# A change to a kernel

A Trainium2 kernel in raw Bass. Each change is traced through the code before it is run; then its result is given, and at the end why.

## The inputs

From the reference program:

~~~python
kernel_name = 'mk_seq_preln_d1_jaxref_r8_2951e1'
_drawn_inputs = setup_inputs
def setup_inputs(seed: int=0):
    np.random.seed(seed)
    _w = jnp.asarray
    def _L0_attn_setup():
        import jax, jax.numpy as jnp
        import numpy as np
        DIM = 128
        HEADS = 16
        DIM_HEAD = 64
        SCALE = 16.0
        EPS = 1e-05
        def layernorm(x, g):
            mean = jnp.mean(x, axis=-1, keepdims=True)
            var = jnp.var(x, axis=-1, keepdims=True)
            return (x - mean) * jax.lax.rsqrt(var + EPS) * g
        def l2norm(t):
            return t / jnp.maximum(jnp.linalg.norm(t, axis=-1, keepdims=True), 1e-12)
        key = jax.random.key(seed)
        ks = jax.random.split(key, 5)
        inner = HEADS * DIM_HEAD
        x = jax.random.normal(ks[0], (2, 256, DIM), dtype=jnp.float32)
        Wq = jax.random.normal(ks[1], (inner, DIM), dtype=jnp.float32) * 0.02
        Wkv = jax.random.normal(ks[2], (2 * DIM_HEAD, DIM), dtype=jnp.float32) * 0.02
        Wout = jax.random.normal(ks[3], (DIM, inner), dtype=jnp.float32) * 0.02
        g1 = jnp.ones((DIM,), dtype=jnp.float32)
        g2 = jnp.ones((DIM,), dtype=jnp.float32)
        return {'x': x, 'g1': g1, 'Wq': Wq, 'Wkv': Wkv, 'Wout': Wout, 'g2': g2}
    _L0_attn_in = _L0_attn_setup()
    def _L0_ffn_setup():
        import jax, jax.numpy as jnp
        import numpy as np
        import math
        N_EXP = 8
        TOP_K = 2
        CAPACITY_FACTOR = 1.25
        def _capacity(num_tokens):
            cap = math.floor(TOP_K * CAPACITY_FACTOR * num_tokens / N_EXP)
            cap += cap % 2
            return int(cap)
        key = jax.random.key(seed)
        k1, k2, k3, k4 = jax.random.split(key, 4)
        B, C, d = (4, 128, 128)
        x = jax.random.normal(k1, (B, C, d), dtype=jnp.float32)
        w_g = jax.random.normal(k2, (d, N_EXP), dtype=jnp.float32) * 0.02
        c_fc = jax.random.normal(k3, (N_EXP, d, 4 * d), dtype=jnp.float32) * 0.02
        c_proj = jax.random.normal(k4, (N_EXP, 4 * d, d), dtype=jnp.float32) * 0.02
        return {'x': x, 'w_g': w_g, 'c_fc': c_fc, 'c_proj': c_proj}
    _L0_ffn_in = _L0_ffn_setup()
    _d = {'L0_attn_x': _L0_attn_in['x'], 'L0_attn_g1': _L0_attn_in['g1'], 'L0_attn_Wq': _L0_attn_in['Wq'], 'L0_attn_Wkv': _L0_attn_in['Wkv'], 'L0_attn_Wout': _L0_attn_in['Wout'], 'L0_attn_g2': _L0_attn_in['g2'], 'L0_ffn_w_g': _L0_ffn_in['w_g'], 'L0_ffn_c_fc': _L0_ffn_in['c_fc'], 'L0_ffn_c_proj': _L0_ffn_in['c_proj']}
    _x0 = _d['L0_attn_x']
    _d['L0_attn_x'] = jax.random.normal(jax.random.fold_in(jax.random.key(seed), 1), (8, 512, 128), dtype=_x0.dtype)
    del _x0
    return _d
def setup_inputs(seed=0):
    import zlib
    import numpy as np
    out = dict(_drawn_inputs(seed))
    spreads = {'L0_attn_g1': (1.0, 0.2), 'L0_attn_g2': (1.0, 0.2)}
    factors = {}
    for name, (base, spread) in spreads.items():
        noise = np.random.default_rng([zlib.crc32(name.encode()), seed]).standard_normal(out[name].shape)
        drawn = base * np.exp(spread * noise) if base else spread * noise
        out[name] = jnp.asarray(drawn.astype(out[name].dtype))
    for name, factor in factors.items():
        out[name] = (out[name] * factor).astype(out[name].dtype)
    return out
~~~

## The kernel

This version passes the check below. Parts that the changes do not touch are left out, as marked.

~~~python
from contextlib import ExitStack
import numpy as np
import concourse.bass as bass
from concourse import mybir
ALU = mybir.AluOpType
ACT = mybir.ActivationFunctionType
F32 = mybir.dt.float32
BF16 = mybir.dt.bfloat16
F32R = mybir.dt.float32r
U32 = mybir.dt.uint32
I32 = mybir.dt.int32
AX_X = mybir.AxisListType.X
P = 128
TOPK = 2
EPS = 1e-5
SCALE = 16.0
# ... lines 17 to 34 stand in the diff
    B, N, D = x.shape
    NT = N // P
    T = B * N
    HD = wqT.shape[1]
    DH = wkvT.shape[1] // 2
    H = HD // DH
    PAIRS = H // 2
    E = w_g.shape[1]
# ... lines 43 to 47 left out
    GT = 2
# ... lines 49 to 65 left out
    with ExitStack() as ctx:
        def sb(name, shape, dt=F32):
            return ctx.enter_context(nc.sbuf_tensor(name, shape, dt))
        def ps(name, shape, dt=F32):
            return ctx.enter_context(nc.psum_tensor(name, shape, dt))
        def sem(name):
            return ctx.enter_context(nc.semaphore(name))
# ... lines 73 to 76 left out
        wo_sb = sb("wo_sb", [P, PAIRS, D])
# ... lines 78 to 81 left out
        before = sb("before", [P, P], BF16)
# ... lines 83 to 96 left out
        kv_sb = sb("kv_sb", [P, NT, 2 * DH])
# ... lines 98 to 100 left out
        k_two = sb("k_two", [P, NT, 2, DH])
        q_tok = sb("q_tok", [P, NT, HD])
        q_sq = sb("q_sq", [P, 8, N])
        q_ss = sb("q_ss", [P, 2, NT, 8])
        q_tmp = sb("q_tmp", [P, NT, 8])
        minus_half = sb("minus_half", [P, NT])
        q_unit = sb("q_unit", [P, 2, NT, 8])
# ... lines 108 to 117 stand in the diff
        yn = sb("yn", [P, NT, D])
        x1_all = sb("x1_all", [P, B * NT, D])
# ... lines 120 to 124 left out
        rows = sb("rows", [P, NT, TOPK, ROW])
        x1T = sb("x1T", [P, N])
        logits = sb("logits", [P, NT, E])
# ... lines 128 to 151 left out
        y_sb = sb("y_sb", [P, 2, GT, D])
        hT_flat = hT[:].rearrange("p a c n -> p (a c n)")
        wq_in_sb = hT_flat[:, 0:HD]
        wkv_in_sb = hT_flat[:, HD:HD + 2 * DH]
# ... lines 156 to 170 stand in the diff
            "xn_ready", "xnT_ps", "xnT_hi_ready", "xnT_ready", "kv_ps", "kv_out", "q_ps",
# ... lines 172 to 184 stand in the diff
        (xtT_ps, xtT_ready, h_ready, gelu_done, y2_ps, y2_ready, dest_ready) = [sem(n) for n in (
            "xtT_ps", "xtT_ready", "h_ready", "gelu_done", "y2_ps", "y2_ready", "dest_ready")]
        sent = [sem(f"sent{i}") for i in range(2)]
        comb_loaded = [sem(f"comb_loaded{i}") for i in range(4)]
        (comb_sum, out_ready, stored) = [sem(n) for n in ("comb_sum", "out_ready", "stored")]
        block = ctx.enter_context(nc.Block())
        def bank(job):
            return rotating[ORDER.index(job) % 2]
        def past(n):
            return max(n, 0) if isinstance(n, int) else n
# ... lines 195 to 201 left out
        def prob_block(jt, it):
            return {0: it * P, 1: 512 + (it - 1) * P, 2: 1024 + (it - 2) * P, 3: 896}[jt]
# ... lines 204 to 260 left out
        def _(pool):
# ... lines 262 to 276 left out
            def keys_norm(n):
# ... lines 278 to 280 left out
                for a in range(2):
                    last = nc.gpsimd.tensor_tensor(k_two[:, :, a, :], kv_sb[:, :, 0:DH],
# ... lines 283 to 288 left out
            def q_scale(n, half, its):
                pool.wait_ge(q_root, ROOT_STEPS * (2 * n + half + 1))
                for it in its:
                    q = q_tok[:, it, half * 512:half * 512 + 512].rearrange("p (h d) -> p h d", d=DH)
                    nc.gpsimd.tensor_tensor(q, q, q_unit[:, half, it, :].unsqueeze(2).broadcast_to([P, 8, DH]),
                                            ALU.mult).then_inc(q_normed, 1)
            def causal(b, p, s):
                pool.wait_ge(exp_done, 24 * b + 3 * p + s + 1)
                pool.sem_inc(waits_apart, 1)
                for jt, i0, n, c in score_blocks(s):
                    v = probs[:, p % 2, :, 512 * s + c:512 * s + c + P]
# ... lines 300 to 305 stand in the diff
                        pool.wait_ge(slots_ready, b + 1)
                        pool.wait_ge(x1_kept, b + 1)
# ... lines 308 to 315 left out
            pool.dma_start(dispatch_init, pad_rows[:].rearrange("p q r -> p (q r)").unsqueeze(1).broadcast_to(
# ... lines 317 to 319 left out
                q_scale(0, half, range(NT))
            def run(b, has_rows, has_next):
# ... lines 322 to 332 stand in the diff
            run(0, False, True)
            run(1, False, True)
# ... lines 335 to 340 stand in the diff
            pool.wait_ge(init_done, 16)
            def groups(m):
# ... lines 343 to 359 left out
        def _(act):
            def q_copy(n, j):
                half, it = divmod(j, NT)
                act.wait_ge(q_ps, 8 * n + j + 1)
                act.wait_ge(qT_ps, past(8 * n))
                act.wait_ge(q_summed, past(8 * n))
                src = bank(f"q{j}")
                nc.scalar.copy(q_tok[:, it, half * 512:half * 512 + 512], src[:])
                nc.scalar.activation(q_sq[:, j, :], src[:], ACT.Square).then_inc(q_squared, 1)
            def qT_copy(n, p):
                act.wait_ge(qT_ps, 8 * n + p + 1)
# ... lines 371 to 387 stand in the diff
                n = (512, 512, 256)[s]
                c = 512 * s
                slot = (p + s) % 2
                nc.scalar.activation(probs[:, p % 2, :, c:c + n], scores[slot][:, :, 0:n], ACT.Exp,
                                     scale=SCALE).then_inc(exp_done, 1)
# ... lines 393 to 424 stand in the diff
                    g = GROUPS * m + k
                    act.wait_ge(h_ready, g + 1)
                    act.wait_ge(y2_ps, past(g - 1))
# ... lines 428 to 430 left out
        def _(pe):
            def scores_step(b, p, s):
                g = 24 * b + 3 * p + s
                pe.wait_ge(exp_done, past(g - 1))
                if s == 0:
                    pe.wait_ge(qT_ready, 8 * b + p + 1)
                    if p == 0:
                        pe.wait_ge(kT_ready, b + 1)
                slot = scores[(p + s) % 2]
                for jt, i0, n, c in score_blocks(s):
                    for k_part in (kT_hi, kT_lo):
                        for head in range(2):
                            last = nc.tensor.matmul(slot[:, head, c:c + n], k_part[:, jt * P:jt * P + P],
# ... lines 444 to 480 stand in the diff
                return evacuated(before[-1], 0) if before else None
            def transposes_in(tile_of, dst):
                for it in range(NT):
                    last = nc.tensor.transpose(dst[:, it * P:it * P + P], tile_of(it), ident[:])
                return last
            def a_job(n, job, free):
                dst = bank(job)
                if free is not None:
                    pe.wait_ge(*free)
                if job == "xnT":
                    pe.wait_ge(xn_ready, n + 1)
                    transposes_in(lambda it: xn[:, it, :], dst).then_inc(xnT_ps, 1)
                elif job == "kv":
                    pe.wait_ge(xnT_ready, n + 1)
                    for it in range(NT):
                        tile = slice(it * P, it * P + P)
                        nc.tensor.matmul(dst[:, tile], xnT_hi[:, tile], wkv_hi[:], start=True, stop=False)
                        nc.tensor.matmul(dst[:, tile], xnT_hi[:, tile], wkv_lo[:], start=False, stop=False)
                        last = nc.tensor.matmul(dst[:, tile], xnT_lo[:, tile], wkv_hi[:], start=False, stop=True)
                    last.then_inc(kv_ps, 1)
                elif job == "kT":
                    pe.wait_ge(k_normed, n + 1)
                    transposes_in(lambda it: k_two[:, it].rearrange("p a d -> p (a d)"), dst).then_inc(kT_ps, 1)
                elif job.startswith("qT"):
                    p = int(job[2:])
                    pe.wait_ge(q_normed, 8 * n + (4 if p < 4 else 8))
                    transposes_in(lambda it: q_tok[:, it, p * P:p * P + P], dst).then_inc(qT_ps, 1)
                else:
                    half, it = divmod(int(job[1:]), NT)
                    tile, heads = slice(it * P, it * P + P), slice(half * 512, half * 512 + 512)
                    nc.tensor.matmul(dst[:], xnT_hi[:, tile], wq_hi[:, heads], start=True, stop=False)
# ... lines 512 to 544 stand in the diff
            pe.wait_ge(consts_ready, 2)
            for job in FIRST_ORDER:
                if job == "kv":
                    pe.wait_ge(w_split, 2)
                a_job(0, job, first_bank_user(job))
            pe.wait_ge(wo_in, 16)
            pe.wait_ge(wg_in, 16)
            def run(b, has_prev, has_next):
                for p in range(PAIRS):
                    pb, pp = (b, p - 1) if p >= 1 else (b - 1, 7)
                    has_values = p >= 1 or has_prev
                    def jobs(place):
                        if has_next and p in A_JOBS:
                            for job in A_JOBS[p][place]:
                                a_job(b + 1, job, bank_user(job, b, has_prev, has_next))
# ... lines 560 to 605 stand in the diff
                if r == 0:
                    pe.wait_ge(xt_loaded[u], 16 * (m + 1))
                pe.wait_ge(xtT_ready, past(GROUPS * m + k - 1))
                for i in range(GT):
                    last = nc.tensor.transpose(banks[k % 2][:, i * P:i * P + P], xt[u][:, GT * r + i, 0:D], ident[:])
                last.then_inc(xtT_ps, 1)
            def up(m, k):
# ... lines 613 to 618 left out
                for c in range(FC):
                    last = nc.tensor.matmul(h_ps[k % 2][:, c, :], fc_sb[u][:, c * P:c * P + P], xtT[:, k % 2, :],
                                            start=True, stop=True)
                last.then_inc(h_ready, 1)
            def down(m, k):
# ... lines 624 to 627 left out
                for i in range(GT):
                    for c in range(FC):
                        last = nc.tensor.matmul(pv[k % 2][:, i * P:i * P + P], hT[:, k % 2, c, i * P:i * P + P],
# ... lines 631 to 634 left out
            def groups(m):
                first = isinstance(m, int) and m == 0
# ... lines 637 to 651 left out
        def _(dve):
# ... lines 653 to 672 left out
            def moments(src, stats, mv, var, rstd, tmp, step, at, gain=1.0, guard=EPS):
                for it in range(NT):
                    last = v.bn_stats(stats[:, it, :], src[:, it, :])
# ... lines 676 to 678 left out
                for it in range(NT):
                    last = v.bn_aggr(mv[:, it, :], stats[:, it, :])
# ... lines 681 to 685 left out
            def normalise(src, dst, mv, rstd, done):
                for it in range(NT):
                    last = v.tensor_scalar(dst(it), src[:, it, :], mv[:, it, 0:1], rstd[:, it:it + 1],
# ... lines 689 to 695 left out
            def a_job(n, job):
                if job == "xnT":
                    dve.wait_ge(xnT_ps, n + 1)
                    dve.wait_ge(q_ps, past(8 * n))
                    v.tensor_scalar(xnT_hi[:], bank(job)[:], g1_col[:, 0:1], None, ALU.mult).then_inc(xnT_hi_ready, 1)
                    dve.wait_ge(xnT_hi_ready, n + 1)
# ... lines 702 to 715 stand in the diff
                    p = int(job[2:])
                    dve.wait_ge(qT_hi_ready, 8 * n + p + 1)
                    v.tensor_tensor(qT[DH:P, p, 0, :], bank(job)[0:DH, :], qT[0:DH, p, 0, :].bitcast(F32), ALU.subtract)
                    v.tensor_tensor(qT[0:DH, p, 1, :], bank(job)[DH:P, :], qT[DH:P, p, 1, :].bitcast(F32),
                                    ALU.subtract).then_inc(qT_ready, 1)
            def key_sums(n):
                dve.wait_ge(kv_out, n + 1)
                v.tensor_tensor(k_sq[:], kv_sb[:, :, 0:DH], kv_sb[:, :, 0:DH], ALU.mult).then_inc(k_step, 1)
                dve.wait_ge(k_step, 2 * n + 1)
                v.tensor_reduce(k_ss[:], k_sq[:], AX_X, ALU.add).then_inc(k_step, 1)
                dve.wait_ge(k_step, 2 * n + 2)
                v.tensor_scalar(k_ss[:], k_ss[:], TINY_K, None, ALU.max).then_inc(k_guarded, 1)
            def q_sums(n, js):
                for j in js:
                    half, it = divmod(j, NT)
                    dve.wait_ge(q_squared, 8 * n + j + 1)
                    v.tensor_reduce(q_ss[:, half, it, :], q_sq[:, j, :].rearrange("p (h d) -> p h d", d=DH),
                                    AX_X, ALU.add).then_inc(q_summed, 1)
                    if it == NT - 1:
# ... lines 735 to 737 left out
                        dve.wait_ge(q_normed, past(8 * n + NT * (half - 1)))
                        flat = [a.rearrange("p t h -> p (t h)") for a in (q_ss[:, half], q_unit[:, half], q_tmp[:])]
# ... lines 740 to 760 stand in the diff
                dve.wait_ge(x1_kept, past(b))
                normalise(y_tok, lambda it: yn[:, it, :], c_mv, c_rstd, y_normed)
                dve.wait_ge(y_normed, b + 1)
                v.tensor_tensor(yn[:], yn[:], g2_row[:].unsqueeze(1).broadcast_to([P, NT, D]),
                                ALU.mult).then_inc(y_scaled, 1)
                dve.wait_ge(y_scaled, b + 1)
                v.tensor_tensor(yn[:], yn[:], x_res[:], ALU.add).then_inc(x1_ready, 1)
            def x1_moments(b):
                dve.wait_ge(x1_ready, b + 1)
                moments(yn, c_stats, c_mv, c_var, c_rstd, c_tmp, c_step, C_STEPS * b + MOMENT_STEPS)
# ... lines 771 to 782 stand in the diff
                for k in range(TOPK):
                    src = logits if k == 0 else lg_rest
                    v.tensor_reduce(top[:, k, :], src[:], AX_X, ALU.max).then_inc(r_step, 1)
                    dve.wait_ge(r_step, at + 6 * k + 1)
                    v.tensor_tensor(eq[:], src[:], top[:, k, :].unsqueeze(2).broadcast_to([P, NT, E]),
                                    ALU.is_equal).then_inc(r_step, 1)
                    dve.wait_ge(r_step, at + 6 * k + 2)
                    v.tensor_tensor(eq[:], eq[:], e_down[:], ALU.mult).then_inc(r_step, 1)
# ... lines 791 to 793 left out
                    last = v.tensor_tensor(mask[:, :, k, :], e_down[:],
# ... lines 795 to 804 left out
                v.tensor_scalar(den[:], gap_exp[:], 1.0, None, ALU.add).then_inc(r_step, 1)
                dve.wait_ge(r_step, at + 11)
                v.reciprocal(w1[:], den[:]).then_inc(r_step, 1)
                dve.wait_ge(r_step, at + 12)
                v.tensor_tensor(rows[:, :, 1, D], gap_exp[:], w1[:], ALU.mult)
                v.tensor_copy(rows[:, :, 0, D], w1[:])
            def ranks_out(b):
                dve.wait_ge(rank_ps, b + 1)
# ... lines 813 to 825 stand in the diff
                v.tensor_tensor(rank[:].rearrange("p t k e -> p t (k e)"), rank[:].rearrange("p t k e -> p t (k e)"),
                                mask[:].rearrange("p t k e -> p t (k e)"), ALU.mult).then_inc(rank_step, 1)
                dve.wait_ge(rank_step, at + 2)
                dve.wait_ge(rank_out, b + 2)
                v.tensor_tensor(first_sel[:], mask[:, :, 1, :],
                                count[:, 0, :].unsqueeze(1).broadcast_to([P, NT, E]), ALU.mult).then_inc(rank_step, 1)
                dve.wait_ge(rank_step, at + 3)
# ... lines 833 to 845 left out
                v.tensor_scalar(slot_f[:, :, 0], slot_f[:, :, 0], float(E * CAP), None, ALU.add)
                v.tensor_scalar(slot_f[:, :, 1], slot_f[:, :, 1], float(E * CAP + CAP - 1), None, ALU.add).then_inc(rank_step, 1)
                dve.wait_ge(rank_step, at + 7)
                v.tensor_tensor(slot_f[:], slot_f[:], over[:], ALU.add).then_inc(rank_step, 1)
                dve.wait_ge(rank_step, at + 8)
                v.tensor_copy(slot_u[:], slot_f[:]).then_inc(slots_ready, 1)
            v.memset(zero_rows[:], 0.0).then_inc(memset_ready, 1)
# ... lines 853 to 859 stand in the diff
            dve.wait_ge(consts_ready, 2)
# ... lines 861 to 876 left out
            def run(b, has_prev, has_next):
                for p in range(PAIRS):
                    pb, pp = (b, p - 1) if p >= 1 else (b - 1, 7)
                    has_values = p >= 1 or has_prev
                    def jobs(place):
                        if has_next and p in A_JOBS:
                            for job in A_JOBS[p][place]:
# ... lines 884 to 938 stand in the diff
            slots(b)
# ... lines 940 to 952 left out
            def weigh(m, k):
# ... lines 954 to 957 left out
                for i in range(GT):
                    t = GT * r + i
                    last = v.tensor_scalar(y_sb[:, k % 2, i, :], pv[k % 2][:, i * P:i * P + P],
# ... lines 961 to 963 left out
            def groups(m):
                first = isinstance(m, int) and m == 0
# ... lines 966 to 1007 left out
~~~

## The check

Each version is built for the chip and then run in the instruction-level simulator with its race detector on. The run must end, and the outputs must be finite and agree with the reference within bounds. A version can fail by a data race, a semaphore race, a deadlock, NaN or inf, wrong values, a read of memory that it has not written, or a refusal by the build. The simulator fills memory that was never written with NaN and refuses most reads of bytes that still belong to an earlier tile. The race detector takes semaphore waits and drains, with what follows from them, as order. Queue order serves between TensorE's matmuls and transposes, except in the row-tile case below; on another engine it does not order a compute instruction's write after an earlier compute instruction's read, whatever the distance. It also counts as data races, when nothing orders them, two engines on one PSUM bank and 32-partition quadrant, reads included; two matmuls from different row tiles of one tiling mode into one bank and quadrant; and two Pool instructions in which different Q7 cores both read or both write the same 16 partitions, the cores being counted from each operand's start partition. A wait on an engine's compute instruction covers its earlier compute instructions. Most reads of SBUF or PSUM bytes last written under another tensor's name are refused, padding included.

## Change 1, to the kernel above

~~~diff
--- before.py
+++ after.py
@@ -17,18 +17,19 @@
 CAPACITY_FACTOR = 1.25
 A_JOBS = {
     0: [[], [], ["xnT"]],
-    1: [["kv"], ["q0"], ["q1"]],
-    2: [["q2"], ["q3"], ["q4"]],
-    3: [["q5"], ["q6"], ["q7"]],
-    4: [[], ["qT0"], ["qT1"]],
+    1: [["kv"], [], ["q0"]],
+    2: [["q1"], ["q2"], ["q3"]],
+    3: [["q4"], ["q5"], ["q6"]],
+    4: [["q7"], ["qT0"], ["qT1"]],
     5: [["qT2"], ["qT3"], []],
     6: [[], ["qT4"], ["qT5"]],
     7: [["qT6"], ["kT"], ["qT7"]],
 }
-Q_SUMS = {2: [0, 1, 2], 3: [3, 4], 4: [5, 6], 5: [7]}
+Q_SUMS = {2: [0, 1], 3: [2, 3], 4: [4, 5, 6], 5: [7]}
 Q_SCALES = {3: (0, {1: [0], 2: [1]}), 4: (0, {0: [2], 1: [3]}), 5: (1, {1: [0], 2: [1]}), 6: (1, {0: [2], 1: [3]})}
-ORDER = ["oT6", "xnT", "oT7", "kv", "q0", "q1", "q2", "q3", "q4", "oT0", "q5", "q6", "oT1", "q7", "oT2", "qT0", "qT1",
-         "oT3", "qT2", "qT3", "oT4", "x1T", "qT4", "qT5", "oT5", "qT6", "kT", "qT7"]
+ORDER = ["xnT", "y0", "y1", "kv", "q0", "q1", "q2", "q3", "q4", "q5", "q6", "x1T", "q7", "qT0", "qT1",
+         "logits", "qT2", "qT3", "ranks", "qT4", "qT5", "qT6", "kT", "qT7"]
+OF_LAST = ("y0", "y1", "x1T", "logits", "ranks")
 FIRST_ORDER = ["xnT", "kv"] + [f"q{j}" for j in range(8)] + [f"qT{p}" for p in range(7)] + ["kT", "qT7"]
 ROOT_STEPS = 8
 def build(nc, x, g1, wqT, wkvT, woT, g2, w_g, c_fc, c_proj, out):
@@ -108,10 +109,10 @@
         kT_hi = sb("kT_hi", [P, N], F32R)
         kT_lo = sb("kT_lo", [P, N], F32R)
         qT = sb("qT", [P, PAIRS, 2, N], F32R)
-        v_one = sb("v_one", [P, NT, DH + 1])
+        v_ones = sb("v_ones", [P, NT, 3 * DH])
+        sums = sb("sums", [P, 2, N])
+        den_inv = sb("den_inv", [P, N])
         probs = sb("probs", [P, 2, 2, 1280])
-        rsum = sb("rsum", [P, 2, NT])
-        o_tok = sb("o_tok", [P, 2, NT, 2 * DH])
         oT = sb("oT", [P, PAIRS, N])
         x_res = sb("x_res", [P, NT, D])
         y_tok = sb("y_tok", [P, NT, D])
@@ -156,15 +157,13 @@
         scores = [ps(f"scores{i}", [P, 2, 512]) for i in range(2)]
         pv = [ps(f"pv{i}", [P, 512]) for i in range(2)]
         rotating = [ps(f"rotating{i}", [P, 512]) for i in range(2)]
-        pv_v = [t[:, 0:NT * (DH + 1)].rearrange("p (t d) -> p t d", t=NT) for t in pv]
-        y_cols, lg_cols, rank_cols = slice(384, 384 + D), slice(384, 384 + NT * E), slice(384, 384 + (NT + 1) * TOPK * E)
         h_ps = [t[:].rearrange("p a (c n) -> p (a c) n", n=GT * P) for t in scores]
         (wq_in, wkv_in, wo_in, wg_in, g_in, init_done, x_loaded, xres_loaded,
          consts_ready, pool_const, memset_ready) = [sem(n) for n in (
             "wq_in", "wkv_in", "wo_in", "wg_in", "g_in", "init_done", "x_loaded", "xres_loaded",
             "consts_ready", "pool_const", "memset_ready")]
-        (scores_ready, exp_done, masked, pv_ready, o_normed) = [sem(n) for n in (
-            "scores_ready", "exp_done", "masked", "pv_ready", "o_normed")]
+        (scores_ready, exp_done, masked, pv_ready, pv_out, den_ready, o_normed) = [sem(n) for n in (
+            "scores_ready", "exp_done", "masked", "pv_ready", "pv_out", "den_ready", "o_normed")]
         (xn_ready, xnT_ps, xnT_hi_ready, xnT_ready, kv_ps, kv_out, q_ps, q_squared,
          q_summed, q_guarded, q_root, q_normed, k_guarded, k_root, k_normed, kT_ps, kT_hi_ready, kT_ready, qT_ps, qT_hi_ready, qT_ready,
          v_ready, w_hi_ready, w_split) = [sem(n) for n in (
@@ -172,13 +171,13 @@
             "q_squared", "q_summed", "q_guarded", "q_root", "q_normed", "k_guarded", "k_root", "k_normed", "kT_ps",
             "kT_hi_ready", "kT_ready",
             "qT_ps", "qT_hi_ready", "qT_ready", "v_ready", "w_hi_ready", "w_split")]
-        (oT_ps, oT_ready, y_ps, y_copied, y_normed, y_scaled, x1_ready, x1_kept, rows_ready, x1T_ps, x1T_ready, lg_ps,
+        (y_ps, y_copied, y_normed, y_scaled, x1_ready, x1_kept, rows_ready, x1T_ps, x1T_ready, lg_ps,
          lg_ready, gap_ready, gap_exp_ready, mask_ready, rank_ps, rank_out, slots_ready, dispatched) = [sem(n) for n in (
-            "oT_ps", "oT_ready", "y_ps", "y_copied", "y_normed", "y_scaled", "x1_ready", "x1_kept", "rows_ready", "x1T_ps",
+            "y_ps", "y_copied", "y_normed", "y_scaled", "x1_ready", "x1_kept", "rows_ready", "x1T_ps",
             "x1T_ready", "lg_ps", "lg_ready", "gap_ready", "gap_exp_ready", "mask_ready", "rank_ps", "rank_out",
             "slots_ready", "dispatched")]
-        (ln_step, k_step, rs_step, c_step, r_step, rank_step) = [sem(n) for n in (
-            "ln_step", "k_step", "rs_step", "c_step", "r_step", "rank_step")]
+        (ln_step, k_step, c_step, r_step, rank_step) = [sem(n) for n in (
+            "ln_step", "k_step", "c_step", "r_step", "rank_step")]
         waits_apart = sem("waits_apart")
         w_loaded = [sem(f"w_loaded{u}") for u in range(2)]
         xt_loaded = [sem(f"xt_loaded{u}") for u in range(2)]
@@ -300,6 +299,12 @@
                     last = nc.gpsimd.affine_select(out=v, in_=v, compare_op=ALU.is_ge, fill=0.0, base=0,
                                                    pattern=[[0, 2], [1, P]], channel_multiplier=-1)
                 last.then_inc(masked, 1)
+            def divide(b, p, head):
+                pool.wait_ge(den_ready, 16 * b + 2 * p + head + 1)
+                if p == 0 and head == 0:
+                    pool.wait_ge(y_ps, past(2 * b))
+                own = slice(head * DH, head * DH + DH)
+                nc.gpsimd.tensor_tensor(oT[own, p, :], sums[own, head, :], den_inv[own, :], ALU.mult).then_inc(o_normed, 1)
             def dispatch_rows(b, parts):
                 for i in parts:
                     if i == 0:
@@ -322,11 +327,13 @@
                 for p in range(PAIRS):
                     for s in range(3):
                         causal(b, p, s)
+                        if s >= 1 and (p > 0 or not (isinstance(b, int) and b == 0)):
+                            divide(*((b, p - 1) if p > 0 else (b - 1, 7)), s - 1)
                         if has_next and p == 2 and s == 2:
                             keys_norm(b + 1)
                         if has_next and p in Q_SCALES and s in Q_SCALES[p][1]:
                             q_scale(b + 1, Q_SCALES[p][0], Q_SCALES[p][1][s])
-                        if p == 6 and s == 1 and not (isinstance(b, int) and b == 0):
+                        if p == 5 and s == 0 and not (isinstance(b, int) and b == 0):
                             keep_x1(b - 1)
                         if has_rows and 3 * p + s < TOPK * NT:
                             dispatch_rows(b - 2, [3 * p + s])
@@ -335,6 +342,8 @@
             with pool.Fori(2, B - 1) as b:
                 run(b, True, True)
             run(B - 1, True, False)
+            for head in range(2):
+                divide(B - 1, 7, head)
             dispatch_rows(B - 2, range(TOPK * NT))
             keep_x1(B - 1)
             dispatch_rows(B - 1, range(TOPK * NT))
@@ -371,17 +380,39 @@
                 src = bank(f"qT{p}")
                 nc.scalar.copy(qT[0:DH, p, 0, :], src[0:DH, :])
                 nc.scalar.copy(qT[DH:P, p, 1, :], src[DH:P, :]).then_inc(qT_hi_ready, 1)
-            def oT_copy(b, p):
-                act.wait_ge(oT_ps, 8 * b + p + 1)
-                if p == 0:
-                    act.wait_ge(y_ps, past(NT * b))
-                nc.scalar.copy(oT[:, p, :], bank(f"oT{p}")[:]).then_inc(oT_ready, 1)
+            def kv_copy(n):
+                act.wait_ge(kv_ps, n + 1)
+                act.wait_ge(k_normed, past(n))
+                act.wait_ge(v_ready, past(n))
+                nc.scalar.copy(kv_sb[:].rearrange("p t d -> p (t d)"), bank("kv")[:]).then_inc(kv_out, 1)
+            def kT_copy(n):
+                act.wait_ge(kT_ps, n + 1)
+                act.wait_ge(scores_ready, past(24 * n))
+                nc.scalar.copy(kT_hi[:], bank("kT")[:]).then_inc(kT_hi_ready, 1)
+            def y_copy(b, i):
+                act.wait_ge(y_ps, 2 * b + i + 1)
+                nc.scalar.copy(y_tok[:, 2 * i:2 * i + 2, :].rearrange("p t d -> p (t d)"),
+                               bank(f"y{i}")[:, 0:2 * D]).then_inc(y_copied, 1)
+            def values_out(b, p, head):
+                h = 16 * b + 2 * p + head
+                act.wait_ge(pv_ready, h + 1)
+                act.wait_ge(o_normed, past(h - 1))
+                nc.scalar.copy(sums[:, head, :], pv[head][:]).then_inc(pv_out, 1)
+            def x1T_copy(b):
+                act.wait_ge(x1T_ps, b + 1)
+                nc.scalar.copy(x1T[:], bank("x1T")[:]).then_inc(x1T_ready, 1)
+            def a_job(n, job):
+                if job == "kv":
+                    kv_copy(n)
+                elif job == "kT":
+                    kT_copy(n)
+                elif job.startswith("qT"):
+                    qT_copy(n, int(job[2:]))
+                elif job.startswith("q"):
+                    q_copy(n, int(job[1:]))
             def jobs(n, p, place):
                 for job in A_JOBS[p][place] if p in A_JOBS else []:
-                    if job.startswith("qT"):
-                        qT_copy(n, int(job[2:]))
-                    elif job.startswith("q"):
-                        q_copy(n, int(job[1:]))
+                    a_job(n, job)
             def exp(b, p, s):
                 act.wait_ge(scores_ready, 24 * b + 3 * p + s + 1)
                 act.wait_ge(pv_ready, past(16 * b + 2 * (p - 1)))
@@ -393,32 +424,39 @@
             def gap_exponential(b):
                 act.wait_ge(gap_ready, b + 1)
                 nc.scalar.activation(gap_exp[:], gap[:], ACT.Exp).then_inc(gap_exp_ready, 1)
-            for j in range(8):
-                q_copy(0, j)
-            for p in range(PAIRS):
-                qT_copy(0, p)
+            for job in FIRST_ORDER:
+                a_job(0, job)
             def run(b, has_prev, has_next):
                 for p in range(PAIRS):
+                    pb, pp = (b, p - 1) if p >= 1 else (b - 1, 7)
+                    has_values = p >= 1 or has_prev
                     exp(b, p, 0)
+                    if p == 1 and has_prev:
+                        y_copy(b - 1, 0)
                     exp(b, p, 1)
-                    if p < 2 and has_prev:
-                        oT_copy(b - 1, p + 6)
-                    if p >= 3:
-                        oT_copy(b, 0 if p == 3 else p - 2)
+                    if p == 1 and has_prev:
+                        y_copy(b - 1, 1)
+                    if has_values:
+                        values_out(pb, pp, 0)
+                    if p == 4 and has_prev:
+                        x1T_copy(b - 1)
                     if has_next:
                         jobs(b + 1, p, 0)
                     exp(b, p, 2)
                     if has_next:
                         jobs(b + 1, p, 1)
-                    if p == 3:
-                        oT_copy(b, 1)
+                    if has_values:
+                        values_out(pb, pp, 1)
                     if has_next:
                         jobs(b + 1, p, 2)
-                    if p == 6 and has_prev:
+                    if p == 5 and has_prev:
                         gap_exponential(b - 1)
             batches(act, run)
-            oT_copy(B - 1, 6)
-            oT_copy(B - 1, 7)
+            for head in range(2):
+                values_out(B - 1, 7, head)
+            for i in range(2):
+                y_copy(B - 1, i)
+            x1T_copy(B - 1)
             gap_exponential(B - 1)
             def groups(m):
                 for k in range(GROUPS):
@@ -444,37 +482,32 @@
                                                     qT[:, p, head, i0:i0 + n], start=(k_part is kT_hi),
                                                     stop=(k_part is kT_lo))
                 last.then_inc(scores_ready, 1)
-            def values(b, p, head, extra=None):
-                h = 16 * b + 2 * p + head
-                pe.wait_ge(o_normed, past(h - 1))
-                if extra is not None:
-                    extra()
+            def values(b, p, head):
+                pe.wait_ge(pv_out, past(16 * b + 2 * p + head - 1))
                 pe.wait_ge(masked, 24 * b + 3 * p + 3)
                 if p == 0:
                     pe.wait_ge(v_ready, b + 1)
-                for it in range(NT):
-                    for jt in range(it + 1):
-                        c = prob_block(jt, it)
-                        last = nc.tensor.matmul(pv_v[head][:, it, :], probs[:, p % 2, head, c:c + P],
-                                                v_one[:, jt, :], start=(jt == 0), stop=(jt == it))
+                sides = slice(DH, 3 * DH) if head == 0 else slice(0, 2 * DH)
+                for jt in range(NT):
+                    c = prob_block(jt, jt)
+                    n = N - jt * P
+                    last = nc.tensor.matmul(pv[head][:, jt * P:N], v_ones[:, jt, sides],
+                                            probs[:, p % 2, head, c:c + n], start=(jt == 0), stop=(jt == NT - 1))
                 last.then_inc(pv_ready, 1)
             def evacuated(job, n):
-                for name, done in (("oT", oT_ready), ("qT", qT_ready), ("x1T", x1T_ready), ("xnT", xnT_ready),
-                                   ("kv", kv_out), ("kT", kT_ready), ("q", q_squared)):
+                for name, done, per_batch in (
+                        ("qT", qT_ready, 8), ("q", q_squared, 8), ("y", y_copied, 2), ("x1T", x1T_ready, 1),
+                        ("xnT", xnT_ready, 1), ("kv", kv_out, 1), ("kT", kT_ready, 1), ("logits", lg_ready, 1),
+                        ("ranks", rank_out, 1)):
                     if job.startswith(name):
-                        of_eight = name in ("oT", "qT", "q")
-                        return done, (8 * n + int(job[len(name):]) + 1 if of_eight else n + 1)
-            def batch_of(job, b):
-                return b - 1 if job in ("oT6", "oT7", "x1T") else b if job.startswith("oT") else b + 1
+                        i = int(job[len(name):]) if per_batch > 1 else 0
+                        first = 1 if name == "ranks" else 0
+                        return done, per_batch * n + i + 1 + first
             def bank_user(job, b, has_prev, has_next):
                 at = ORDER.index(job)
                 for other in reversed(ORDER[at % 2:at:2]):
-                    if other in ("oT6", "oT7", "x1T"):
-                        there = has_prev
-                    else:
-                        there = other.startswith("oT") or has_next
-                    if there:
-                        return evacuated(other, batch_of(other, b))
+                    if has_prev if other in OF_LAST else has_next:
+                        return evacuated(other, b - 1 if other in OF_LAST else b + 1)
                 return evacuated(ORDER[-2 + at % 2], b)
             def first_bank_user(job):
                 before = [o for o in FIRST_ORDER[:FIRST_ORDER.index(job)] if bank(o) is bank(job)]
@@ -512,33 +545,34 @@
                     nc.tensor.matmul(dst[:], xnT_hi[:, tile], wq_lo[:, heads], start=False, stop=False)
                     nc.tensor.matmul(dst[:], xnT_lo[:, tile], wq_hi[:, heads],
                                      start=False, stop=True).then_inc(q_ps, 1)
-            def o_transposes(b, p, free):
-                pe.wait_ge(o_normed, 16 * b + 2 * p + 2)
+            def out_projection(b, i, free):
+                pe.wait_ge(o_normed, 16 * b + 16)
                 pe.wait_ge(*free)
-                transposes_in(lambda it: o_tok[:, p % 2, it, :], bank(f"oT{p}")).then_inc(oT_ps, 1)
-            def out_projection(b, it):
-                pe.wait_ge(oT_ready, 8 * b + 8)
-                for c in range(PAIRS):
-                    last = nc.tensor.matmul(pv[(it + 1) % 2][:, y_cols], oT[:, c, it * P:it * P + P],
-                                            wo_sb[:, c, :], start=(c == 0), stop=(c == PAIRS - 1))
+                for t in range(2):
+                    it = 2 * i + t
+                    for c in range(PAIRS):
+                        last = nc.tensor.matmul(bank(f"y{i}")[:, t * D:t * D + D], oT[:, c, it * P:it * P + P],
+                                                wo_sb[:, c, :], start=(c == 0), stop=(c == PAIRS - 1))
                 last.then_inc(y_ps, 1)
             def x1_transposes(b, free):
                 pe.wait_ge(rows_ready, b + 1)
                 pe.wait_ge(*free)
                 transposes_in(lambda it: rows[:, it, 0, 0:D], bank("x1T")).then_inc(x1T_ps, 1)
-            def router(b):
+            def router(b, free):
                 pe.wait_ge(x1T_ready, b + 1)
+                pe.wait_ge(*free)
                 for it in range(NT):
-                    last = nc.tensor.matmul(pv[1][:, 384 + it * E:384 + it * E + E], x1T[:, it * P:it * P + P],
+                    last = nc.tensor.matmul(bank("logits")[:, it * E:it * E + E], x1T[:, it * P:it * P + P],
                                             wg_sb[:], start=True, stop=True)
                 last.then_inc(lg_ps, 1)
-            def ranks(b):
+            def ranks(b, free):
                 pe.wait_ge(mask_ready, b + 1)
+                pe.wait_ge(*free)
                 W2 = TOPK * E
                 m = mask[:].rearrange("p t k e -> p t (k e)")
                 for it in range(NT + 1):
                     for jt in range(min(it + 1, NT)):
-                        last = nc.tensor.matmul(pv[1][:, 384 + it * W2:384 + it * W2 + W2],
+                        last = nc.tensor.matmul(bank("ranks")[:, it * W2:it * W2 + W2],
                                                 before[:] if jt == it else ones[:], m[:, jt, :],
                                                 start=(jt == 0), stop=(jt == min(it, NT - 1)))
                 last.then_inc(rank_ps, 1)
@@ -560,46 +594,34 @@
                     def free(job):
                         return bank_user(job, b, has_prev, has_next)
                     scores_step(b, p, 0)
-                    if p < 2 and has_prev:
-                        o_transposes(b - 1, p + 6, free(f"oT{p + 6}"))
-                    if p >= 4:
-                        o_transposes(b, p - 2, free(f"oT{p - 2}"))
+                    if p == 1 and has_prev:
+                        out_projection(b - 1, 0, free("y0"))
                     scores_step(b, p, 1)
+                    if p == 1 and has_prev:
+                        out_projection(b - 1, 1, free("y1"))
                     if has_values:
-                        project = has_prev and p in (2, 3)
-                        values(pb, pp, 0, (lambda: out_projection(b - 1, 2 * p - 3)) if project else None)
-                    if p == 3:
-                        o_transposes(b, 0, free("oT0"))
+                        values(pb, pp, 0)
+                    if p == 4 and has_prev:
+                        x1_transposes(b - 1, free("x1T"))
+                    if p == 5 and has_prev:
+                        router(b - 1, free("logits"))
                     if p == 6 and has_prev:
-                        x1_transposes(b - 1, free("x1T"))
+                        ranks(b - 1, free("ranks"))
                     jobs(0)
                     scores_step(b, p, 2)
                     jobs(1)
                     if has_values:
-                        extra = None
-                        if has_prev:
-                            extra = {1: lambda: out_projection(b - 1, 0), 2: lambda: out_projection(b - 1, 2),
-                                     6: lambda: router(b - 1), 7: lambda: ranks(b - 1)}.get(p)
-                        values(pb, pp, 1, extra)
-                    if p == 3:
-                        o_transposes(b, 1, free("oT1"))
+                        values(pb, pp, 1)
                     jobs(2)
             batches(pe, run)
             b = B - 1
-            o_transposes(b, 6, evacuated("oT5", b))
             values(b, 7, 0)
             values(b, 7, 1)
-            o_transposes(b, 7, evacuated("oT6", b))
-            for it in range(NT):
-                if it < 2:
-                    pe.wait_ge(o_normed, 16 * b + 16)
-                else:
-                    pe.wait_ge(y_copied, NT * b + it - 1)
-                out_projection(b, it)
-            x1_transposes(b, evacuated("oT7", b))
-            pe.wait_ge(y_copied, NT * b + NT)
-            router(b)
-            ranks(b)
+            out_projection(b, 0, evacuated("ranks", b - 1))
+            out_projection(b, 1, evacuated("ranks", b - 1))
+            x1_transposes(b, evacuated("y1", b))
+            router(b, evacuated("y1", b))
+            ranks(b, evacuated("logits", b))
             banks = rotating
             def transposes(m, k):
                 u, r = divmod(k, GR)
@@ -702,14 +724,7 @@
                     v.scalar_tensor_tensor(out=xnT_lo[:], in0=bank(job)[:], scalar=g1_col[:, 0:1],
                                            in1=xnT_hi[:].bitcast(F32), op0=ALU.mult,
                                            op1=ALU.subtract).then_inc(xnT_ready, 1)
-                elif job == "kv":
-                    dve.wait_ge(kv_ps, n + 1)
-                    dve.wait_ge(kT_ps, past(n))
-                    v.tensor_copy(kv_sb[:].rearrange("p t d -> p (t d)"), bank(job)[:]).then_inc(kv_out, 1)
                 elif job == "kT":
-                    dve.wait_ge(kT_ps, n + 1)
-                    dve.wait_ge(scores_ready, past(24 * n))
-                    v.tensor_copy(kT_hi[:], bank(job)[:]).then_inc(kT_hi_ready, 1)
                     dve.wait_ge(kT_hi_ready, n + 1)
                     v.tensor_tensor(kT_lo[:], bank(job)[:], kT_hi[:].bitcast(F32), ALU.subtract).then_inc(kT_ready, 1)
                 elif job.startswith("qT"):
@@ -740,21 +755,16 @@
                         inverse_root(*flat, q_root, ROOT_STEPS * (2 * n + half))
             def values_in(b):
                 dve.wait_ge(pv_ready, past(16 * b))
-                v.tensor_copy(v_one[:, :, 0:DH], kv_sb[:, :, DH:2 * DH]).then_inc(v_ready, 1)
+                v.tensor_copy(v_ones[:, :, DH:2 * DH], kv_sb[:, :, DH:2 * DH]).then_inc(v_ready, 1)
             def o_norm(b, p, head):
                 h = 16 * b + 2 * p + head
-                dve.wait_ge(pv_ready, h + 1)
-                dve.wait_ge(oT_ps, past(8 * b + p - 1))
-                v.reciprocal(rsum[:, head, :].unsqueeze(2), pv_v[head][:, :, DH:DH + 1]).then_inc(rs_step, 1)
-                dve.wait_ge(rs_step, h + 1)
-                v.tensor_tensor(o_tok[:, p % 2, :, head * DH:head * DH + DH], pv_v[head][:, :, 0:DH],
-                                rsum[:, head, :].unsqueeze(2).broadcast_to([P, NT, DH]), ALU.mult).then_inc(o_normed, 1)
-            def y_copy(b, it):
-                dve.wait_ge(y_ps, NT * b + it + 1)
-                v.tensor_copy(y_tok[:, it, :], pv[(it + 1) % 2][:, y_cols]).then_inc(y_copied, 1)
+                dve.wait_ge(pv_out, h + 1)
+                dve.wait_ge(o_normed, past(h - 1))
+                own, other = slice(head * DH, head * DH + DH), slice(DH - head * DH, 2 * DH - head * DH)
+                v.reciprocal(den_inv[own, :], sums[other, head, :]).then_inc(den_ready, 1)
             C_STEPS = 2 * MOMENT_STEPS
             def y_moments(b):
-                dve.wait_ge(y_copied, NT * b + NT)
+                dve.wait_ge(y_copied, 2 * b + 2)
                 moments(y_tok, c_stats, c_mv, c_var, c_rstd, c_tmp, c_step, C_STEPS * b)
             def x1_from_y(b):
                 dve.wait_ge(xres_loaded, 16 * (b + 1))
@@ -771,12 +781,9 @@
             def x1_norms(b):
                 dve.wait_ge(dispatched, PADS + 128 * b)
                 normalise(yn, lambda it: rows[:, it, 0, 0:D], c_mv, c_rstd, rows_ready)
-            def x1T_copy(b):
-                dve.wait_ge(x1T_ps, b + 1)
-                v.tensor_copy(x1T[:], bank("x1T")[:]).then_inc(x1T_ready, 1)
             def logits_out(b):
                 dve.wait_ge(lg_ps, b + 1)
-                v.tensor_copy(logits[:].rearrange("p t e -> p (t e)"), pv[1][:, lg_cols]).then_inc(lg_ready, 1)
+                v.tensor_copy(logits[:].rearrange("p t e -> p (t e)"), bank("logits")[:, 0:NT * E]).then_inc(lg_ready, 1)
             def choose(b):
                 at = 12 * b
                 dve.wait_ge(lg_ready, b + 1)
@@ -813,13 +820,13 @@
                 at = 8 * b
                 W2 = TOPK * E
                 v.tensor_tensor(rank[:].rearrange("p t k e -> p t (k e)"),
-                                pv[1][:, rank_cols].rearrange("p (t w) -> p t w", t=NT + 1)[:, 0:NT, :],
+                                bank("ranks")[:, 0:(NT + 1) * W2].rearrange("p (t w) -> p t w", t=NT + 1)[:, 0:NT, :],
                                 count[:].rearrange("p k e -> p (k e)").unsqueeze(1).broadcast_to([P, NT, W2]), ALU.add)
                 v.tensor_scalar(rows[:, :, 0, D + 1], token_id[:], 0.0, None, ALU.add)
                 v.tensor_scalar(rows[:, :, 1, D + 1], token_id[:], float(T), None, ALU.add).then_inc(rank_step, 1)
                 dve.wait_ge(rank_step, at + 1)
                 v.tensor_tensor(count[:].rearrange("p k e -> p (k e)"), count[:].rearrange("p k e -> p (k e)"),
-                                pv[1][:, 384 + NT * W2:384 + NT * W2 + W2], ALU.add).then_inc(rank_out, 1)
+                                bank("ranks")[:, NT * W2:NT * W2 + W2], ALU.add).then_inc(rank_out, 1)
             def slots(b):
                 at = 8 * b
                 v.tensor_scalar(token_id[:], token_id[:], float(N), None, ALU.add)
@@ -853,7 +860,7 @@
             v.memset(pad_rows[:, :, 0:D + 1], 0.0).then_inc(memset_ready, 1)
             v.memset(pad_rows[:, :, D + 1:ROW], FAR).then_inc(memset_ready, 1)
             v.memset(count[:], 0.0).then_inc(rank_out, 1)
-            v.memset(v_one[:, :, DH:DH + 1], 1.0).then_inc(memset_ready, 1)
+            v.memset(v_ones[:], 1.0).then_inc(memset_ready, 1)
             dve.wait_ge(memset_ready, 4)
             dve.wait_ge(rank_out, 1)
             dve.wait_ge(g_in, 32)
@@ -884,55 +891,43 @@
                                 a_job(b + 1, job)
                     if p == 0 and has_next:
                         input_norms(b + 1)
-                    if has_prev and p == 6:
+                    if p == 4 and has_prev:
                         x1_norms(b - 1)
-                    if has_prev and p in (2, 3):
-                        dve.wait_ge(pv_ready, 16 * pb + 2 * pp + 1)
-                        y_copy(b - 1, 2 * p - 3)
                     if has_values:
                         o_norm(pb, pp, 0)
-                    if has_prev and p == 6:
-                        x1T_copy(b - 1)
+                    if p == 5 and has_prev:
+                        logits_out(b - 1)
+                    if p == 6 and has_prev:
+                        ranks_out(b - 1)
                     jobs(0)
+                    if p == 1 and has_next:
+                        key_sums(b + 1)
+                    if p == 2 and has_prev:
+                        y_moments(b - 1)
                     if has_next:
                         q_sums(b + 1, Q_SUMS.get(p, []))
-                    if has_prev and p == 4:
-                        x1_from_y(b - 1)
                     jobs(1)
-                    if has_prev and p in (1, 2, 6, 7):
-                        dve.wait_ge(pv_ready, 16 * pb + 2 * pp + 2)
-                    if has_prev and p in (1, 2):
-                        y_copy(b - 1, 2 * p - 2)
-                    if has_prev and p == 6:
-                        logits_out(b - 1)
-                    if has_prev and p == 7:
-                        ranks_out(b - 1)
                     if has_values:
                         o_norm(pb, pp, 1)
                     if p == 0:
                         values_in(b)
-                    if p == 1 and has_next:
-                        key_sums(b + 1)
-                    if has_prev and p == 3:
-                        y_moments(b - 1)
-                    if has_prev and p == 5:
+                    if p == 2 and has_prev:
+                        x1_from_y(b - 1)
+                    if p == 3 and has_prev:
                         x1_moments(b - 1)
-                    if has_prev and p == 6:
+                    if p == 5 and has_prev:
                         choose(b - 1)
                     jobs(2)
-                    if has_prev and p == 7:
+                    if p == 6 and has_prev:
                         slots(b - 1)
             batches(dve, run)
             b = B - 1
             o_norm(b, 7, 0)
             o_norm(b, 7, 1)
-            for it in range(NT):
-                y_copy(b, it)
             y_moments(b)
             x1_from_y(b)
             x1_moments(b)
             x1_norms(b)
-            x1T_copy(b)
             logits_out(b)
             choose(b)
             ranks_out(b)
~~~

### Trace

1. Hunks in order.
- Tables: `A_JOBS`, `Q_SUMS` shifted; `ORDER` has 24 jobs, new `y0 y1 logits ranks`; `OF_LAST`.
- SBUF: `v_ones [P,NT,192]`, `sums [P,2,N]`, `den_inv [P,N]`; `rsum`, `o_tok` removed.
- PSUM views `pv_v`, `y_cols` removed; semaphores `pv_out`, `den_ready` added.
- Pool: `divide` writes `oT`; `keep_x1` moves to p=5, s=0.
- ACT: `kv_copy`, `kT_copy`, `y_copy`, `values_out`, `x1T_copy`; `gap_exponential` at p=5.
- PE: `values` transposed; `evacuated`, `bank_user`; projection, router, ranks into rotating banks; new tail.
- DVE: copies removed; `o_norm` is one reciprocal; schedule moved; `v_ones` memset.

2. Banks, `ORDER.index % 2`. Bank 0: xnT, y1, q0, q2, q4, q6, q7, qT1, qT2, ranks, qT5, kT. Bank 1: y0, kv, q1, q3, q5, x1T, qT0, logits, qT3, qT4, qT6, qT7. PE issue order: p0 xnT; p1 y0, y1, kv, q0; p2 q1–q3; p3 q4–q6; p4 x1T, q7, qT0, qT1; p5 logits, qT2, qT3; p6 ranks, qT4, qT5; p7 qT6, kT, qT7. That matches `ORDER`. Wrap-around: xnT waits `kT_ready` b+1, y0 waits `qT_ready` 8b+8. For b=0, kv falls to `ORDER[-1]`, `qT_ready` 8. Each evacuation count is raised by the bank's last reader.

3. `values`. `prob_block(jt, jt)` = 0, 512, 1024, 896 with n = 512, 384, 256, 128, contiguous over it ≥ jt. jt=0 starts and writes all 512 columns; later ones accumulate on set bits. Head 0: `slice(DH, 3*DH)` is [v | ones], values on partitions 0–63, sums on 64–127. Head 1: `slice(0, 2*DH)` is the mirror. `o_norm` reads `other`, writes `own`; `divide` uses `own` for all three operands, so starts agree and `oT[:, p]` keeps head 0 on rows 0–63. `v_ones` is fully set by the memset, covered by `memset_ready` 4.

4. The chain for h = 16b+2p+head. PE waits `pv_out` h−1 (copy h−2 of the same `pv` bank); ACT waits `pv_ready` h+1 and `o_normed` h−1 (divide h−2, which followed reciprocal h−2); DVE waits `pv_out` h+1, `o_normed` h−1; Pool waits `den_ready` h+1. For h=0, 1 `past` gives 0; h=127 is served by the tails. `oT` rewrite for b=1 waits `y_ps` 2, both projections of batch 0. Closed.

5. Do the two `divide` calls share Q7 partitions? Head 0 operands start at 0, head 1 at 64. Counted from each start, partitions 0–15 are always core 0, 64–79 always core 0 for these instructions. `den_inv`, `sums`, `oT` are touched by no other printed Pool instruction, so no partition group meets two cores.

6. Deadlock at p=1, b=1? PE `out_projection(0,0)` waits `o_normed` 16. Pool issues `divide(0,7,1)` at p=0, s=2 after `causal(1,0,2)`, needing `den_ready` 16, from DVE p=0, from ACT `values_out(0,7,1)` at p=0, from PE `values(0,7,1)` at p=0. All earlier. ACT `y_copy(0,0)` follows `exp(1,1,0)`, whose scores precede the projection. Pool `divide(1,0,0)` at p=1, s=1 needs `y_ps` 2, issued before `values(1,0,0)`. No cycle.

7. `kv_copy(n)` waits `k_normed` n and `v_ready` n. `values_in(n−1)` runs at p=0 of run n−1, the copy at p=1: satisfied, and it closes that read of `kv_sb`. `key_sums(n−1)` precedes it on DVE. `values_in(0)` has no `kv_out` wait, but `key_sums` waits on it; the DVE prologue that calls it for n=0 is left out. `kT_copy(b+1)` waits `scores_ready` 24(b+1), issued at p=7, s=2 before `jobs(1)`.

8. q path. `q_sums` at p=2 needs `q_squared` +2: q1 is `jobs(0)` at p=2. p=3 handles j=2, 3, and j=3 makes the half-0 root; Pool `q_scale` at p=3, s=1 waits for it, then `causal(b,3,2)`. DVE reaches it after `o_norm(b,2,0)`, needing `o_normed` h−1 from Pool's p=2. Fine. p=4 needs q6 (p=3); j=7 at p=5. Pool p=5, s=1 runs `divide` then `q_scale`; DVE runs `logits_out`, `qT2`, `q_sums`, all fed by PE work before `scores_step(b,5,2)`. qT0 at p=4 needs `q_normed` 8n+4 from Pool p=4, s=1, reached without `exp` s=2 dependence on it.

9. Moved ACT writes. `y_copy(b)` overwrites `y_tok`, read by `x1_from_y(b−1)` on DVE. Chain: `y_ps` ← `o_normed` 16b+16 ← `den_ready` 16b+16, a later DVE instruction. Covered. `x1T_copy(b)` against `router(b−1)`: `x1T_ps` b+1 is a later PE instruction. `x1_from_y(b)` waits `x1_kept` b, raised at p=5 of the previous run. `x1_norms(b−1)` at p=4 waits `dispatched`, issued by p=2. `choose` at p=5 meets `gap_exponential` at the end of ACT's p=5, whose `values_out(b,4,1)` does not depend on `choose`.

10. Tail, b=7. In run 7 `has_next` is false. Bank 1: y0(6), x1T(6) waits `y_copied` 13, logits(6) waits `x1T_ready` 7. Bank 0: y1(6) waits `kT_ready` 8, ranks(6) waits `y_copied` 14. Tail projections wait `rank_out` 6+1+1 = 8, raised by `ranks_out(6)`, after `logits_out(6)` on DVE: both banks free. `x1_transposes` (bank 1) waits `y_copied` 16. `router` (bank 1) waits `x1T_ready` 8, the copy of that bank. `ranks` (bank 0) waits `lg_ready` 8, which follows `y_copied` 16. Closed.

11. After the tail: `banks = rotating`, and `transposes(m, k)` writes `banks[k % 2]`. Before the change ranks and logits lived in `pv[1]`; now `ranks_out(7)` reads bank 0. First transpose waits `xt_loaded[u]` 16 and `xtT_ready` 0. The load reads dispatched rows, which wait `slots_ready` b+1, raised after `ranks_out(7)`. The load's own waits are left out; a wait for the last dispatch among them would give the order. `down` writes `pv`, last read by `values_out(7,7,·)`, upstream of the projection.

12. Legality. `reciprocal(den_inv[own], sums[other])` has one SBUF input, 64 partitions, output shifted by 64; the unchanged `v.tensor_tensor(qT[DH:P, ...], bank(job)[0:DH, :], ...)` shows the same shift built. `kT_copy` writes F32R from ACT as `qT_copy` does. fp32 stationary 128×128 with fp32 moving n ≤ 512 fits one bank. Pool touches SBUF only.

13. Space per partition. Added: `v_ones` 3072, `sums` 4096, `den_inv` 2048 = 9216 bytes. Removed: 1040 + 32 + 4096 = 5168. Net +4048. Many tensors are left out, so the total cannot be formed. Semaphores: two added, three removed.

14. Semaphore order. `o_normed`, `pv_out`, `den_ready`, `y_copied`, `kv_out` each have one incrementing engine. On Pool at p=0, head 0, two waits precede one instruction, on different semaphores. `o_norm` for h overwrites `den_inv[own]`, last read by divide h−2, under `o_normed` h−1.

15. Weighing. No printed line gives an unordered access, cycle or wrong index. The riskiest new access is the rewrite of `sums` and `den_inv` across three engines, closed by `wait_ge(o_normed, past(h - 1))` on ACT and DVE; next is bank 0 after the tail, resting on the dispatch chain. Residual risks are SBUF space and an unseen race. The forecast is a pass.

Verdict before the run: it passes the check (chance of passing: 66 in 100).

### Result

The version failed with a data race.

~~~text
RaceCondition: Serialization hazard (Pool instruction with Q7 core 4 reading SBUF partitions 64-79 then Pool instruction with Q7 core 0 reading SBUF partitions 64-79): the earlier instruction is Pool instruction #36 and engine Pool is only synchronized with Pool instructions through #31 when the current instruction issues; two Q7 cores both reading, or both writing, the same 16 SBUF partitions at the same time can corrupt data and hang the Pool engine (seen on trn2 hardware). Make the Pool engine wait for the earlier instruction's completion before it issues the current one.
Earlier instruction:
I-210 :  PL TensorScalarAffineSelect out=[dt.float32@probs_set+3584:[[5120, 128], [1280, 2], [1, 128]]] in=[R[Pool_zero], dt.float32@probs_set+3584:[[5120, 128], [1280, 2], [1, 128]]] base=0 pattern=[[0, 2], [1, 128]] channel_multiplier=-1 compare_op=AluOpType.is_ge fill_value=nan  update:S[masked]++1
Current instruction:
I-212 :  PL TensorTensor wait:S[den_ready]>=2 out=[dt.float32@oT_set+262144:[[4096, 64], [1, 512]]] in=[dt.float32@sums_set+66048:[[1024, 64], [1, 512]], dt.float32@den_inv_set+32768:[[512, 64], [1, 512]]] op=AluOpType.mult  update:S[o_normed]++1
~~~

## Trying a fix

The message pairs Pool #36, the `affine_select` of `causal(0, 1, 2)` (`probs_set+3584` = 2560 + 1024), with `divide(0, 0, 1)` (`den_ready` >= 2; `oT_set+262144` is partition 64). Cores count from the operand's start: partitions 64-79 belong to core 4 in the full-height select and core 0 in the divide. Pool is synchronized only through #31, since `den_ready` says nothing of #36. Step 5 compared the divides only with themselves; change 1's `own` slice for head 1 sets the fault off. The reverse order is equally open: `keys_norm`, `q_scale` or the next `causal` follows that divide. A repair can make Pool wait on `masked` before each head 1 divide in the loop and on `o_normed` after it. The loop holds both counts; inside `divide`, the tail would need a `masked` count never reached. `keep_x1` after the tail likely spans all partitions too.

~~~diff
--- before.py
+++ after.py
@@ -329,5 +329,9 @@
                         causal(b, p, s)
                         if s >= 1 and (p > 0 or not (isinstance(b, int) and b == 0)):
+                            if s == 2:
+                                pool.wait_ge(masked, 24 * b + 3 * p + 3)
                             divide(*((b, p - 1) if p > 0 else (b - 1, 7)), s - 1)
+                            if s == 2:
+                                pool.wait_ge(o_normed, 16 * b + 2 * p)
                         if has_next and p == 2 and s == 2:
                             keys_norm(b + 1)
@@ -345,4 +349,5 @@
             for head in range(2):
                 divide(B - 1, 7, head)
+            pool.wait_ge(o_normed, 16 * B)
             dispatch_rows(B - 2, range(TOPK * NT))
             keep_x1(B - 1)
~~~

After `causal(b, p, 2)` `masked` stands at 24b+3p+3, and after the head 1 divide `o_normed` stands at 16b+2p, also for p = 0. Each wait names Pool work already issued, so no cycle arises. The tail needs no `masked` wait: no select follows the last counted one, and its two divides use disjoint partitions. `o_normed` ends at 16B. The remaining risk is a second race in the moved schedule or after the tail, which the early stop hid. Chance of passing: 72 in 100.

The patched version failed with a data race.

~~~text
RaceCondition: Serialization hazard (Pool instruction with Q7 core 4 reading SBUF partitions 64-79 then Pool instruction with Q7 core 0 reading SBUF partitions 64-79): the earlier instruction completes at semaphore $159 >= 48 and engine Pool has only waited for $159 >= 16 when the current instruction issues; two Q7 cores both reading, or both writing, the same 16 SBUF partitions at the same time can corrupt data and hang the Pool engine (seen on trn2 hardware). Make the Pool engine wait for the earlier instruction's completion before it issues the current one.
Earlier instruction:
[cut]
~~~

### A second try, on top of the first

The first fault, against `causal`, no longer shows; the patch fell short for Pool's DMAs. The printed message names $159 >= 48 against >= 16; what follows "Earlier instruction:" is cut. Steps of 16 mean a DMA, and core 0 at partition 64 means a head 1 divide. The semaphore is likely `dispatched`: with `PADS` likely 16, 48 is 16 + 2 * 16, the second dispatch. In `run(2, ...)`, `dispatch_rows` issues parts 0 and 1 at p = 0, s = 0 and 1, then `divide(1, 7, 1)` runs at s = 2. `masked` tells nothing of a DMA's completion. The repair must wait for every dispatch issued so far: 2, 5, 8 parts at p = 0, 1, 2, on top of `PADS` + 128(b - 2). The `o_normed` wait already covers later dispatches.

~~~diff
--- before.py
+++ after.py
@@ -331,4 +331,6 @@
                             if s == 2:
                                 pool.wait_ge(masked, 24 * b + 3 * p + 3)
+                                if has_rows and p < 3:
+                                    pool.wait_ge(dispatched, PADS + 128 * (b - 2) + 16 * min(3 * p + 2, TOPK * NT))
                             divide(*((b, p - 1) if p > 0 else (b - 1, 7)), s - 1)
                             if s == 2:
~~~

At b = 2, p = 0 the wait gives 48 if `PADS` is 16, the message's own count. It counts every dispatch issued so far, and later ones are ordered after the wait, so the count is unambiguous. At p = 2 all eight parts are in; the tail's divides come before its dispatches. The DMAs wait for nothing after them, so no cycle. Risks: `PADS` is assumed visible to Pool, and a later race may still be hidden. Chance of passing: 74 in 100.

The patched version passed the check.

The pass confirms the patch as a whole; it was not run on a chip. It cures the conflict by waiting for real completions on both sides of the head 1 divide, and gives up overlap of that divide with Pool's neighbouring work and open dispatches. That $159 is `dispatched` was a guess from the counts, since the earlier instruction is cut; the pass supports it. That `PADS` is 16 stays a guess, but the patch uses the name, on the same base as the printed `dve.wait_ge(dispatched, PADS + 128 * b)`. `pool.wait_ge(o_normed, 16 * B)` was not tested alone; among the printed lines it alone orders the tail's head 1 divide before `dispatch_rows(B - 2, range(TOPK * NT))`.

## Why change 1 failed

The deciding rule comes from the check's description and the message: two unordered Pool instructions race when different Q7 cores both read, or both write, the same 16 partitions, in any tensors, with cores counted from each operand's start.

Before the change, the printed Pool neighbours of the `affine_select` also started at partition 0, so the cores matched.

The second run points to a Pool DMA as a further party: its message counts in steps of 16, and the version passed once Pool waited on `dispatched`, although the earlier instruction itself is cut. A wait on a later compute instruction, such as the one on `masked`, does not cover a DMA's completion.

The message reports corruption and hangs on trn2; this version was not run on a chip.

The trace in hindsight. Step 5 mapped cores only for the two `divide` calls. It closed with "`den_inv`, `sums`, `oT` are touched by no other printed Pool instruction, so no partition group meets two cores." That assumed the rule goes by tensor, but the check states it by partition group.

The step had already put head 1's partitions 64–79 on core 0. The printed loop puts `causal(b, p, s)` directly before `divide`, and `dispatch_rows` in the same loop. Asking which wait covers each of them would have shown the first gap and raised the second, though the body of `dispatch_rows` is partly left out.

Step 15's "No printed line gives an unordered access" is therefore false.

To carry over. When a change adds or moves a Pool instruction, or takes away a wait on Pool, map cores to partitions from each operand's start, for it and for every Pool instruction not ordered with it, DMAs included, whatever tensors they touch. Where two different cores both read, or both write, the same 16 partitions, check that a wait or an explicit drain covers the earlier instruction's completion, a DMA's for example by its own semaphore.
